# Macaron layer with two routed expert feed-forwards around biased rotary attention

A Trainium2 kernel in Tile, and a series of changes to it. Each change is traced through the code, then its result is given.

The kernel runs a routed expert feed-forward (`part0`), attention over 8 sequences of 256 tokens with 16 heads, and a second routed feed-forward (`part1`). Tokens are handled in 4 blocks of 512; routed rows are scattered to DRAM by Pool, loaded back by expert and scattered again to `ys`. Between `plan = Plan()` and `plan.issue()`, calls are only recorded: `note` stores what each operation needs, `order` picks an issue order with a model of engine times and tile slots, and `issue` emits it. `manual_schedule` holds PE, DVE, ACT and SP to that order, and a loop of `behind` calls chains the Pool instructions. The residual tiles `xb_0` to `xb_3` are written before the plan, and `x1b[b]` reuses them in place.

## The inputs

The reference program's inputs, by name, type and shape:

~~~text
L0_attn_x: float32 [8, 256, 128]
L0_attn_qkv_w: float32 [384, 128]
L0_attn_proj_w: float32 [128, 128]
L0_attn_proj_b: float32 [128]
L0_attn_slopes: float32 [16]
L0_ffn_router_w: float32 [128, 8]
L0_ffn_w1: float32 [8, 128, 352]
L0_ffn_v1: float32 [8, 128, 352]
L0_ffn_w2: float32 [8, 352, 128]
L0_ffn_bias: float32 [128]
~~~

## The kernel

This version passes the check below. Parts that the changes do not touch are left out, as marked.

~~~python
from contextlib import ExitStack, nullcontext
import concourse.bass as bass
import concourse.tile as tile
from concourse import mybir
from concourse.masks import make_identity
from concourse._compat import with_exitstack
F32 = mybir.dt.float32
I32 = mybir.dt.int32
U32 = mybir.dt.uint32
AF = mybir.ActivationFunctionType
ALU = mybir.AluOpType
AX = mybir.AxisListType
P = 128
D = 128
E = 8
F = 352
NB, SEQ = 8, 256
NBLK = 4
TT = 4
TB = TT * P
H, HD = 16, 8
LN_EPS = 1e-5
CUTS = (0, 112, 224)
WW = 2 * F + 3 * D
REG = NB * SEQ + P
NT = (2 * NB * SEQ + E * (P - 1)) // P
SPARE = NT - 2 * NB * SEQ // P
ROWS = E * REG + SPARE * P
RW = D + 2
TOK = NB * SEQ
LOADS = 10
MOST = NT - 3
def full_tiles(blocks):
    return (2 * TB * blocks - E * (P - 1)) // P
# ... lines 35 to 50 left out
):
# ... lines 52 to 54 left out
    const = ctx.enter_context(tc.tile_pool(name="const", bufs=1))
    res = ctx.enter_context(tc.tile_pool(name="res", bufs=1))
    work = ctx.enter_context(tc.tile_pool(name="work", bufs=2))
    PS = bass.MemoryType.PSUM
    ps_a = ctx.enter_context(tc.tile_pool(name="ps_a", bufs=4, space=PS))
    ps_b = ctx.enter_context(tc.tile_pool(name="ps_b", bufs=2, space=PS))
    ps_c = ctx.enter_context(tc.tile_pool(name="ps_c", bufs=1, space=PS))
    dram = ctx.enter_context(tc.tile_pool(name="dram", bufs=1, space=bass.MemoryType.DRAM))
    xs0 = []
    for b in range(NBLK):
        t = res.tile([P, TT, D], F32, tag=f"x0_{b}", name=f"x0_{b}")
# ... lines 66 to 69 left out
    rw = const.tile([P, E], F32, name="rw")
    nc.scalar.dma_start(rw, router_w)
    wall = const.tile([P, E, WW], F32, name="wall")
    hb = const.tile([P, D], F32, name="hb")
    pb = const.tile([P, D], F32, name="pb")
    sl = const.tile([P, H], F32, name="sl")
# ... lines 76 to 85 left out
    qkvT = const.tile([P, 3 * D], F32, name="qkvT")
    pwT = const.tile([P, D], F32, name="pwT")
    cs = const.tile([P, 2, 2, 2, HD], F32, name="cs")
# ... lines 89 to 94 left out
    blank = const.tile([P, SPARE + E, RW], F32, name="blank")
    ident = const.tile([P, P], F32, name="ident")
    make_identity(nc, ident)
    half = const.tile([P, TT], F32, name="half")
    nc.vector.memset(half, -0.5)
    before = const.tile([P, P], F32, name="before")
# ... lines 101 to 105 left out
    ones = const.tile([P, P], F32, name="ones")
    nc.gpsimd.memset(ones, 1.0)
    def counting(shape, pattern, name):
        cf = const.tile(shape, F32, name=name)
        ci = cf.bitcast(I32)
        nc.gpsimd.iota(ci, pattern=pattern, base=0, channel_multiplier=0)
        nc.vector.tensor_copy(cf, ci)
        return cf
# ... lines 114 to 117 left out
    for b in range(NBLK):
        t = const.tile([P, 2, TT, RW], F32, tag=f"rows{b}", name=f"rows{b}")
# ... lines 120 to 127 left out
    upto = const.tile([P, E, E], F32, name="upto")
# ... lines 129 to 133 left out
    mask = const.tile([P, 4], F32, name="mask")
    vpad = [const.tile([P, 2, H, 32], F32, tag=f"vp{i}", name=f"vp{i}") for i in range(3)]
    strip = 3 * P
    alibi = const.tile([P, H, strip], F32, name="alibi")
    def behind(ins, other):
        tc.add_manual_dep(
            ins if isinstance(ins, mybir.Instruction) else ins.ins, other,
            mybir.DependencyInfo(
                mybir.DependencyClass.NoSync, mybir.DependencyReason.DATA
            ),
            reason="in the order of the text",
        )
    def attention_constants(other):
        def late(ins):
            behind(ins, other)
# ... lines 149 to 153 left out
        for b in range(NBLK):
            late(keep(part0, b, xs0[b]))
            yield
        for t in vpad:
# ... lines 158 to 160 left out
        di = work.tile([P, 2 * SEQ], F32, tag="yg", name="di", bufs=4)[:, :strip].bitcast(I32)
# ... lines 162 to 165 left out
        df = work.tile([P, 2 * SEQ], F32, tag="yg", name="df", bufs=4)[:, :strip]
# ... lines 167 to 174 left out
    def run(gen):
        for _ in gen:
            pass
    ENG = mybir.EngineType
    PE, DVE, ACT, POOL, SP = ENG.PE, ENG.DVE, ENG.Activation, ENG.Pool, ENG.SP
    class Root:
        def __init__(self, make, slot=None, bufs=0, bank=False):
            self.make, self.slot, self.bufs, self.bank = make, slot, bufs, bank
            self.tile = None
            self.ops = []
        def real(self):
            if self.tile is None:
                self.tile = self.make()
            return self.tile
    class Late:
        def __init__(self, root, steps=(), region=None):
            self.root, self.steps, self.region = root, steps, region
        def __getitem__(self, idx):
            region = self.region
            if not self.steps:
                region = idx if isinstance(idx, tuple) else (idx,)
            return Late(self.root, self.steps + (("__getitem__", (idx,), {}),), region)
        def view(self, name, *a, **k):
            return Late(self.root, self.steps + ((name, a, k),), self.region)
        def rearrange(self, *a, **k):
            return self.view("rearrange", *a, **k)
        def unsqueeze(self, *a):
            return self.view("unsqueeze", *a)
        def to_broadcast(self, *a):
            return self.view("to_broadcast", *a)
        def bitcast(self, *a):
            return self.view("bitcast", *a)
        def real(self):
            t = self.root.real()
            for name, a, k in self.steps:
                t = getattr(t, name)(*a, **k)
            return t
    def real(x):
        return x.real() if isinstance(x, Late) else x
    def meet(a, b):
        if a is None or b is None:
            return True
        for i, j in zip(a, b):
            ends = []
            for x in (i, j):
                if isinstance(x, int):
                    ends.append((x, x + 1))
                else:
                    ends.append((x.start or 0, 1 << 30 if x.stop is None else x.stop))
            if ends[0][1] <= ends[1][0] or ends[1][1] <= ends[0][0]:
                return False
        return True
    class Op:
        def __init__(self, eng, us, due, lands):
            self.eng, self.us, self.due, self.lands = eng, us, due, lands
            self.calls, self.needs, self.roots = [], set(), []
            self.end = None
    class Plan:
        hop = 0.2
        def __init__(self):
            self.ops, self.one, self.due, self.needs = [], None, 0.0, []
            self.pace = 0.0
            self.slots = {}
        def note(self, eng, us, call, reads, writes, lands=0.0):
            op = self.one
            if op is None or op.calls and op.eng is not eng:
                assert op is None
                op = Op(eng, us, self.due, lands)
                op.needs.update(self.needs)
                self.ops.append(op)
                self.due += self.pace
            elif not op.calls:
                op.eng = eng
            op.calls.append(call)
            for late, writing in [(x, False) for x in reads] + [(x, True) for x in writes]:
                root = late.root
                for other, region, wrote in root.ops:
                    if other is op:
                        continue
                    if root.bank and (other.eng is not eng or wrote != writing):
                        op.needs.add(other)
                    elif (wrote or writing) and meet(region, late.region):
                        op.needs.add(other)
                root.ops.append((op, late.region, writing))
                if root not in op.roots:
                    op.roots.append(root)
            return op
        def group(self, us):
            plan = self
            class Group:
                def __enter__(self):
                    plan.one = Op(None, us, plan.due, 0.0)
                    plan.one.needs.update(plan.needs)
                    plan.ops.append(plan.one)
                    plan.due += plan.pace
                    return plan.one
                def __exit__(self, *_):
                    plan.one = None
            return Group()
        def room(self, op, t):
            wanted = {}
            for root in op.roots:
                if root.placed:
                    continue
                line = self.slots.setdefault(root.slot, [])
                k = len(line) + wanted.get(root.slot, 0) - root.bufs
                wanted[root.slot] = wanted.get(root.slot, 0) + 1
                if k >= len(line):
                    return None
                for o, _, _ in line[k].ops if k >= 0 else ():
                    if o.end is None:
                        return None
                    t = max(t, o.end + o.lands + (0.0 if o.eng is op.eng else self.hop))
            return t
        def order(self):
            unmet, then = {}, {op: [] for op in self.ops}
            ready = {e: {} for e in (PE, DVE, ACT, POOL, SP)}
            free = {e: 0.0 for e in ready}
            for op in self.ops:
                for root in op.roots:
                    root.placed = root.slot is None
                for o in op.needs:
                    then[o].append(op)
                unmet[op] = len(op.needs)
                if not op.needs:
                    ready[op.eng][op] = 0.0
            done = []
            while any(ready.values()):
                best = None
                for e, ops in ready.items():
                    can = []
                    for op, t in ops.items():
                        t = self.room(op, max(t, free[e]))
                        if t is not None:
                            can.append((t, op.due, len(can), op))
                    if can:
                        soon = min(can)[0] + 0.1
                        first = min((c for c in can if c[0] <= soon), key=lambda c: c[1:3])
                        if best is None or first[0] < best[0]:
                            best = first
                assert best is not None, "the plan is stuck"
# ... lines 316 to 333 left out
        def issue(self):
            for op in self.order():
                for call in op.calls:
                    call()
    plan = None
    class Hand:
        def __init__(self, engine, eng, us):
            self.engine, self.eng, self.us = engine, eng, us
        def __getattr__(self, name):
            def call(*a, us=None, lands=0.0, **k):
                f = getattr(self.engine, name)
                if plan is None:
                    return f(*[real(x) for x in a], **{n: real(x) for n, x in k.items()})
                outs = [x for n, x in k.items() if n in ("out", "accum_out")]
                ins = [x for n, x in k.items() if n not in ("out", "accum_out")]
                (ins if "out" in k else outs).extend(a[:1])
                ins.extend(a[1:])
                return plan.note(
                    self.eng, us or self.us,
                    lambda: f(*[real(x) for x in a], **{n: real(x) for n, x in k.items()}),
                    [x for x in ins if isinstance(x, Late)],
                    [x for x in outs if isinstance(x, Late)], lands,
                )
            return call
        def do(self, us, call, reads=(), writes=(), lands=0.0):
            if plan is None:
                return call()
            return plan.note(self.eng, us, call, reads, writes, lands)
    te = Hand(nc.tensor, PE, 0.21)
    ve = Hand(nc.vector, DVE, 0.18)
    sc = Hand(nc.scalar, ACT, 0.3)
    gp = Hand(nc.gpsimd, POOL, 0.7)
    sy = Hand(nc.sync, SP, 0.5)
    def new(pool, shape, dtype, tag, name, bufs=None):
        def make():
            return pool.tile(shape, dtype, tag=tag, name=name, bufs=bufs)
        if plan is None:
            return make()
        return Late(Root(
            make, (pool.name, tag), bufs or pool.bufs, pool in (ps_a, ps_b, ps_c)
        ))
    def held(t):
        return t if isinstance(t, Late) else Late(Root(lambda: t))
    def together(us):
        return plan.group(us) if plan is not None else nullcontext()
    early = True
    def scratch(name):
        if early:
            return new(ps_a, [P, TB], F32, "A", name)
        return new(ps_c, [P, TB], F32, "C", name)
# ... lines 384 to 406 left out
    def ln_apply(xt, n, stats, xn, tag, eng):
        mv, rs = stats
        if eng is sc:
            nb = new(work, [P, TT], F32, "nb", f"nb_{tag}")
            ins = ve.scalar_tensor_tensor(nb, mv[:, :, 0], -1.0, rs, ALU.mult, ALU.mult)
            if plan is None:
                norms.append(ins.ins.name)
        for t in range(n):
            if eng is sc:
                sc.activation(
                    xn[:, t, :], xt[:, t, :], AF.Identity, bias=nb[:, t : t + 1],
                    scale=rs[:, t : t + 1], us=0.3,
                )
            else:
                eng.tensor_scalar(
                    xn[:, t, :], xt[:, t, :], mv[:, t, 0:1], rs[:, t : t + 1],
                    ALU.subtract, ALU.mult, us=0.8 if eng is gp else 0.18,
                )
    def ln_turn(xn, n, xnT, tag):
        pt = scratch(f"lnT_{tag}")[:, : n * P]
        with together(0.14 * n):
            for t in range(n):
                te.transpose(pt[:, t * P : (t + 1) * P], xn[:, t, :], ident)
        sc.copy(xnT, pt, us=0.17 + 0.1 * n)
    placed = set()
    def apart(ins, group):
        tc.declare_no_dep(ins.ins, group=group, reason="rows of their own")
        tc.add_to_no_dep_group(group, ins.ins)
        placed.add(ins.ins.name)
    class Part:
        def __init__(self, i):
            self.i = i
            self.xs = dram.tile([ROWS, RW], F32, tag=f"xs{i}", name=f"xs{i}")
            self.ys = dram.tile([2 * TOK + (SPARE + E) * P, D], F32, tag=f"ys{i}", name=f"ys{i}")
            self.next = regions
            self.taken = work.tile([P, E + 1], F32, tag="taken", name=f"taken{i}", bufs=1)
            nc.vector.memset(self.taken, 0.0)
            self.waves = 0
            self.table, self.over = {}, None
            self.xb, self.sums = {}, {}
            self.sent = []
    boths = []
    for i in range(2):
        t = const.tile([P, TT + 1, E], F32, tag=f"both{i}", name=f"both{i}")
        nc.vector.memset(t[:, TT], 0.0)
        boths.append(t)
    def no_rows(part):
        spare = part.xs[E * REG :, :].rearrange("(n p) d -> p n d", p=P)
        apart(nc.sync.dma_start(spare, blank[:, :SPARE, :]), f"xs{part.i}")
    def route(part, b, xnT, tag):
        pl = scratch(f"rl_{tag}")[:, : TT * E].rearrange("p (t e) -> p t e", e=E)
        with together(0.4):
            for t in range(TT):
                te.matmul(pl[:, t, :], xnT[:, t * P : (t + 1) * P], rw, start=True, stop=True)
        best = new(work, [P, TT, E], F32, "r_best", f"r_best_{tag}")
        whose = new(work, [P, TT, E], U32, "r_whose", f"r_whose_{tag}")
        with together(0.6):
            for t in range(TT):
                ve.max(best[:, t, :], pl[:, t, :])
        with together(0.6):
            for t in range(TT):
                ve.max_index(whose[:, t, :], best[:, t, :], pl[:, t, :])
# ... lines 469 to 480 left out
        ve.tensor_tensor(both[:, :TT], pick[:, 0], pick[:, 1], ALU.add)
        pp = scratch(f"rp_{tag}")[:, : (TT + 1) * E].rearrange("p (t e) -> p t e", e=E)
        with together(0.5):
            te.matmul(pp, before, both, start=True, stop=False)
            for t in range(TT):
                n = TT - t
                te.matmul(
                    pp[:, t + 1 :, :], ones, both[:, t : t + 1, :].to_broadcast([P, n, E]),
                    start=False, stop=(n == 1),
                )
        row = new(work, full, F32, "r_row", f"r_row_{tag}")
        ve.tensor_tensor(
            row, pp[:, :TT, :], part.next.unsqueeze(1).to_broadcast(full), ALU.add
        )
        after_b = new(work, [P, E], F32, "r_next", f"r_next_{tag}", 3)
        ve.tensor_tensor(after_b, pp[:, TT, :], part.next, ALU.add)
        part.next = after_b
        prod = new(work, pair, F32, "r_prod", f"r_prod_{tag}")
        at = new(work, [P, 2, TT], I32, "r_at", f"r_at_{tag}")
        ve.tensor_tensor(prod, pick, row.unsqueeze(1).to_broadcast(pair), ALU.mult)
        def total():
            with nc.allow_low_precision("whole numbers below 2**24"):
                nc.vector.tensor_reduce(real(at), real(prod), AX.X, ALU.add)
        ve.do(0.2, total, [prod], [at])
        sm = new(work, [P, TT], F32, "r_sm", f"r_sm_{tag}")
        ve.tensor_reduce(sm, ex, AX.X, ALU.add)
        ve.reciprocal(sm, sm)
        ve.scalar_tensor_tensor(
            rows[b][:, :, :, D + 1].rearrange("p k t -> p t k"), ex[:, :, 0:2], 0.5,
            sm.unsqueeze(2).to_broadcast([P, TT, 2]), ALU.mult, ALU.mult,
        )
        for t in range(TT):
            for k in range(2):
                def scatter(t=t, k=k):
                    apart(
                        nc.gpsimd.indirect_dma_start(
                            out=part.xs, in_=real(rows[b])[:, k, t, :], in_offset=None,
                            out_offset=bass.IndirectOffsetOnAxis(
                                ap=real(at)[:, k, t : t + 1], axis=0
                            ),
                        ),
                        f"xs{part.i}",
                    )
                op = gp.do(1.27, scatter, [rows[b], at], (), 2.4)
                if plan is not None:
                    part.sent.append(op)
    def ffn_prep(part, b, xt, stats, eng):
        i = part.i
        xnT = new(work, [P, TB], F32, "xnT", f"xnT{i}_{b}")
        xn = rows[b][:, 0, :, 0:D]
        ln_apply(xt, TT, stats, xn, f"f{i}_{b}", eng)
        if eng is sc:
            sc.copy(rows[b][:, 1, :, 0:D], xn, us=0.58)
        else:
            gp.tensor_copy(rows[b][:, 1, :, 0:D], xn, us=1.3)
        ln_turn(xn, TT, xnT, f"f{i}_{b}")
        route(part, b, xnT, f"f{i}_{b}")
    def keep(part, b, xt):
        if part.i == 0:
            xb = new(res, [P, TT, D], F32, f"xb_{b}", f"xb_{b}")
        else:
            xb = x1b[b]
        part.xb[b] = xb
        eng = gp if part.i else ve
        return eng.tensor_tensor(
            xb, xt, hb.unsqueeze(1).to_broadcast([P, TT, D]), ALU.add, us=1.3
        )
    def wave(part, n, last):
        i, w = part.i, part.waves
        part.waves += 1
        tag = f"{i}_{w}"
        def small(name, shape):
            return new(work, shape, F32, f"t_{name}", f"t_{name}{tag}", 1)
        if last:
            free = new(work, [P, E], I32, "t_free", f"t_free{i}", 1)
            ve.tensor_copy(free, part.next)
            for e in range(E):
                def pad(e=e):
                    r = nc.sync.value_load(
                        real(free)[0:1, e : e + 1], min_val=0, max_val=E * REG - P
                    )
                    own = blank[:, SPARE + e, :]
                    apart(nc.sync.dma_start(part.xs[bass.ds(r, P), :], own), f"xs{i}")
                op = sy.do(1.1, pad, [free], (), 2.0)
                if plan is not None:
                    part.sent.append(op)
        cnt = small("cnt", [P, E])
        ve.scalar_tensor_tensor(
            cnt, part.next, 0.0 if last else -float(P), regions, ALU.add, ALU.subtract
        )
        more = small("more", [P, E, 16])
        ve.tensor_tensor(
            more, cnt.unsqueeze(2).to_broadcast([P, E, 16]), steps128,
            ALU.is_gt if last else ALU.is_ge, us=0.25,
        )
        nt = small("nt", [P, E])
        ve.tensor_reduce(nt, more, AX.X, ALU.add, us=0.25)
        taken = part.taken
        left = small("left", [P, E])
        ve.tensor_tensor(left, nt, taken[:, :E], ALU.subtract)
        acc = small("acc", [P, E, E])
        ve.tensor_tensor(acc, upto, left.unsqueeze(1).to_broadcast([P, E, E]), ALU.mult)
        end = small("end", [P, E])
        ve.tensor_reduce(end, acc, AX.X, ALU.add)
        past = small("past", [P, last_wave, E])[:, :n, :]
        wide = [P, n, E]
        ve.tensor_tensor(
            past, tiles[:, :n, :], end.unsqueeze(1).to_broadcast(wide), ALU.is_ge, us=0.3
# ... lines 589 to 622 left out
    class Tiles:
        def __init__(self, part):
            self.part, self.j, self.loaded, self.most = part, 0, 0, MOST
            self.first = 0
            self.xr, self.xT, self.hT, self.w, self.ws = {}, {}, {}, {}, {}
            self.banks, self.exps = (), ()
        def where(self, eng, j, k):
            entry = real(self.part.table[j][0])[:, k]
            return eng.value_load(
                entry, min_val=0, max_val=(E - 1) * WW if k else ROWS - P
            )
# ... lines 634 to 638 left out
                def get(j=j, xr=xr):
                    row = self.where(nc.sync, j, 0)
                    ins = nc.sync.dma_start(real(xr), part.xs[bass.ds(row, P), :])
                    tc.add_to_no_dep_group(f"xs{part.i}", ins.ins)
# ... lines 643 to 647 left out
        def turn_x(self, j):
            pt = new(ps_b, [P, P], F32, "B", f"xT{self.part.i}_{j}")
            op = te.transpose(pt, self.xr[j][:, 0:D], ident, us=0.2)
            self.xT[j] = new(work, [P, P], F32, "xT", f"xTs{self.part.i}_{j}", 3)
            if plan is not None:
                op.needs.update(self.banks)
                op.roots.append(self.xT[j].root)
            sc.copy(self.xT[j], pt, us=0.27)
        def weights(self, j):
            ws = self.ws[j] = new(work, [P, 2 * F], F32, "ws", f"ws{self.part.i}_{j}")
            def get():
                w = self.where(nc.vector, j, 1)
                nc.vector.tensor_copy(real(ws), flat[:, bass.ds(w, 2 * F)])
            ve.do(0.6, get, [self.part.table[j][0]], [ws])
        def hidden(self, j):
# ... lines 663 to 665 left out
            for k, p in enumerate((pg, pv)):
                with together(0.64) as op:
                    for c in range(3):
                        at = k * F + CUTS[c]
# ... lines 670 to 681 left out
            def product():
                w = self.where(nc.tensor, j, 1)
                for c in range(3):
                    nc.tensor.matmul(
                        real(py), real(hT)[:, c, :], flat[:, bass.ds(w + 2 * F + c * D, D)],
                        start=(c == 0), stop=(c == 2),
                    )
# ... lines 689 to 691 left out
            def scatter():
                apart(
                    nc.gpsimd.indirect_dma_start(
                        out=self.part.ys, in_=real(yo), in_offset=None,
                        out_offset=bass.IndirectOffsetOnAxis(
                            ap=real(xr)[:, D : D + 1].bitcast(I32), axis=0
                        ),
                    ),
                    f"ys{i}",
                )
            gp.do(1.27, scatter, [yo, xr], (), 2.4)
        def step(self):
            j = self.j
            self.load(j + LOADS - 4)
            if j < self.most:
                self.turn_x(j)
                self.weights(j)
            if self.first <= j - 3 < self.most:
                self.second(j - 3)
            if self.first <= j - 1 < self.most:
                self.hidden(j - 1)
            self.j += 1
            return self.j < self.most + 3
        def others(self):
            _, (over,) = nc.values_load_multi_w_load_instructions(
                real(self.part.over)[0:1, :], min_val=0, max_val=1
            )
            with tc.If(over, preferred_fallthrough_block=False):
                self.j = self.first = self.most
                self.most = NT
                self.load(NT)
                while self.step():
                    pass
    def ffn_sum(part, b, q=slice(0, 2)):
        i, n = part.i, q.stop - q.start
        tag, bufs = ("et", 8) if i else ("yg", 4)
        yg = []
        for k in range(2):
            t = new(work, [P, 2 * n, D], F32, tag, f"yg{i}_{b}_{q.start}_{k}", bufs)
            ys = part.ys[TOK * k + TB * b :][:TB].rearrange("(s p t) d -> p s t d", p=P, t=2)
            (sc if k and (i or b == 0) else sy).dma_start(
                t.rearrange("p (s t) d -> p s t d", t=2), ys[:, q], us=0.5, lands=3.5
            )
            yg.append(t)
        yield
        xb = part.xb[b][:, 2 * q.start : 2 * q.stop]
        ve.tensor_tensor(yg[0], yg[0], xb, ALU.add, us=0.35 * n)
        ve.tensor_tensor(yg[0], yg[0], yg[1], ALU.add, us=0.35 * n)
        part.sums[b, q.start] = yg[0]
    part0 = Part(0)
    work0 = Tiles(part0)
    done = 0
    for b in range(NBLK):
        ffn_prep(part0, b, xs0[b], ln_stats(xs0[b], TT, f"f0_{b}", sc), sc)
        if b + 1 == NBLK:
            behind(nc.gpsimd.memset(blank, 0.0), powers[-1])
            nc.gpsimd.iota(
                blank[:, :, D : D + 1].bitcast(I32), pattern=[[P, SPARE + E], [0, 1]],
                base=2 * TOK, channel_multiplier=1,
            )
            no_rows(part0)
        n = NT if b + 1 == NBLK else max(full_tiles(b + 1), 0)
        if n > done:
            wave(part0, n - done, b + 1 == NBLK)
            work0.load(LOADS)
            done = n
    constants = attention_constants(part0.tabled)
    part1 = Part(1)
    no_rows(part1)
    while work0.step():
        if work0.j > 3:
            next(constants, None)
    run(constants)
    work0.others()
    plan = Plan()
    part0.xb = {b: held(t) for b, t in part0.xb.items()}
    rows = [held(t) for t in rows]
    boths = [held(t) for t in boths]
    vpad = [held(t) for t in vpad]
    part1.taken = held(part1.taken)
    x1b, x2, an, seqs, scored = {}, {}, {}, {}, {}
    def post1(b, eng, q=slice(0, 2)):
        tag = f"a_{b}_{q.start}"
        n = 2 * (q.stop - q.start)
        for _ in ffn_sum(part0, b, q):
            pass
        x1 = part0.sums[b, q.start]
        st = ln_stats(x1, n, tag, eng)
        xn = new(work, [P, TT, D], F32, "xnT", f"an_{tag}")[:, :n]
        if q.start == 0:
            an[b] = new(work, [P, TB], F32, "anT", f"anT_{b}")
            x1b[b] = part0.xb[b]
        ln_apply(x1, n, st, xn, tag, eng)
        gp.tensor_tensor(
            x1b[b][:, 2 * q.start : 2 * q.stop], x1, pb.unsqueeze(1).to_broadcast([P, n, D]),
            ALU.add, us=0.3 * n + 0.1,
        )
        ln_turn(xn, n, an[b][:, q.start * SEQ : q.stop * SEQ], tag)
    def att_prep(s, eng):
        blk, off = s // 2, (s % 2) * SEQ
        qT = new(work, [P, 4, SEQ], F32, "qT", f"qT_{s}")
        kT = new(work, [P, SEQ], F32, "kT", f"kT_{s}")
        vs = vpad[s % 3]
        seqs[s] = (qT, kT, vs)
        turned = []
        for t in range(2):
            pq = scratch(f"qkv_{s}_{t}")[:, : 3 * D]
            te.matmul(
                pq, an[blk][:, off + t * P : off + (t + 1) * P], qkvT, start=True, stop=True,
                us=0.62,
            )
            qk = new(work, [P, 2, H, HD], F32, "qk", f"qk_{s}_{t}")
            sc.copy(qk, pq[:, : 2 * D].rearrange("p (a h d) -> p a h d", a=2, d=HD), us=0.37)
            sc.copy(
                vs[:, t, :, 0:HD], pq[:, 2 * D :].rearrange("p (h d) -> p h d", d=HD), us=0.2
            )
            t1 = new(work, [P, 2, H, HD], F32, "t1", f"t1_{s}_{t}")
            t2 = new(work, [P, 2, H, HD], F32, "t2", f"t2_{s}_{t}")
            def tab(i, d0, d1):
                return cs[:, t, i, :, d0:d1].unsqueeze(2).to_broadcast([P, 2, H, d1 - d0])
            h2 = HD // 2
            a, c = (0.75, 0.45) if eng is gp else (0.43, 0.2)
            eng.tensor_tensor(t1, qk, tab(0, 0, HD), ALU.mult, us=a)
            eng.tensor_tensor(
                t2[:, :, :, 0:h2], qk[:, :, :, h2:HD], tab(1, 0, h2), ALU.mult, us=c
            )
            eng.tensor_tensor(
                t2[:, :, :, h2:HD], qk[:, :, :, 0:h2], tab(1, h2, HD), ALU.mult, us=c
            )
            eng.tensor_tensor(t1, t1, t2, ALU.add, us=a)
            turned.append(t1)
        pts = [scratch(f"qkT_{s}_{a}")[:, :SEQ] for a in range(2)] if early else None
        if pts is None:
            pt = scratch(f"qkT_{s}")
            pts = pt[:, :SEQ], pt[:, SEQ:]
        with together(0.56):
            for a in range(2):
                for t in range(2):
                    te.transpose(
                        pts[a][:, t * P : (t + 1) * P],
                        turned[t][:, a].rearrange("p h d -> p (h d)"), ident,
                    )
        ve.tensor_copy(kT, pts[1], us=0.42)
        if early:
            for j in range(4):
                sc.activation(qT[:, j, :], pts[0], AF.Copy, scale=mask[:, j : j + 1], us=0.37)
        else:
            qa = new(work, [P, SEQ], F32, "oT", f"qa_{s}")
            sc.copy(qa, pts[0], us=0.37)
            for j in range(4):
                gp.tensor_scalar(qT[:, j, :], qa, mask[:, j : j + 1], None, ALU.mult, us=0.92)
    def group(n, s, j, o, release):
        qT, kT, vs = seqs[s]
        sb = [new(ps_a, [P, 2, SEQ], F32, "A", f"s_{s}_{j}_{i}") for i in range(4)]
        plan.due = n
        with together(1.15) as op:
            for qb in range(2):
                for i in range(4):
                    r = slice(32 * i, 32 * i + 32)
                    te.matmul(
                        sb[i][:, qb, :], qT[r, j, qb * P : (qb + 1) * P], kT[r, :],
                        start=True, stop=True,
                    )
        scored[n] = op
        least = new(work, [P, 2, 4], F32, "least", f"least_{s}_{j}")
        last, ets = [], []
        for i in range(4):
            h = 4 * i + j
            plan.due = n + 0.1 + 0.1 * i
            ex = new(work, [P, 2, SEQ], F32, "wide", f"ex_{s}_{j}_{i}", 8)
            for qb in range(2):
                ve.tensor_tensor_reduce(
                    out=ex[:, qb, :], in0=sb[i][:, qb, :],
                    in1=alibi[:, h, P * (1 - qb) : P * (1 - qb) + SEQ],
                    scale=-1.0, scalar=3.0e38, op0=ALU.add, op1=ALU.min,
                    accum_out=least[:, qb, i : i + 1], us=0.345,
                )
                last.append(sc.activation(
                    ex[:, qb, :], ex[:, qb, :], AF.Exp, bias=least[:, qb, i : i + 1],
                    scale=-1.0, us=0.42,
                ))
            plan.due = n + 0.9 + 0.1 * i
            pt = new(ps_b, [P, 2, SEQ], F32, "B", f"eT_{s}_{j}_{i}")
            with together(0.53):
                for kc in range(2):
                    for qb in range(2):
# ... lines 878 to 886 left out
            ets.append(et)
        plan.due = n + 1.4
        po = new(ps_c, [P, SEQ], F32, "O", f"o_{s}_{j}")
        with together(1.07):
            for kc in range(2):
                for i in range(4):
# ... lines 893 to 897 left out
        sc.copy(og, po, us=0.37)
        plan.due = n + 1.8
        pt = new(ps_c, [P, 2, 4, 32], F32, "O", f"ogT_{s}_{j}")
        with together(0.38):
            for qb in range(2):
                te.transpose(
# ... lines 904 to 912 left out
        return last
    work1 = Tiles(part1)
    def after(s, o):
        blk, t0 = s // 2, (s % 2) * 2
        if t0 == 0:
            x2[blk] = new(res, [P, TT, D], F32, f"x0_{blk}", f"x2_{blk}")
        pt = scratch(f"oT_{s}")[:, :SEQ]
        with together(0.28):
            for qb in range(2):
                te.transpose(pt[:, qb * P : (qb + 1) * P], o[:, qb, :], ident)
        oT = new(work, [P, SEQ], F32, "oT", f"oTs_{s}")
        sc.copy(oT, pt, us=0.37)
        pp = scratch(f"pr_{s}")[:, :SEQ].rearrange("p (q d) -> p q d", d=D)
        with together(0.43):
            for qb in range(2):
                te.matmul(
                    pp[:, qb, :], oT[:, qb * P : (qb + 1) * P], pwT, start=True, stop=True
                )
        ve.tensor_tensor(
            x2[blk][:, t0 : t0 + 2, :], pp, x1b[blk][:, t0 : t0 + 2, :], ALU.add, us=0.42
        )
        if s % 2 == 0:
            return
        b = s // 2
        eng = sc if b + 1 == NBLK else gp
        st = ln_stats(x2[b], TT, f"f1_{b}", eng)
        ffn_prep(part1, b, x2[b], st, eng)
        due = plan.due
        plan.due = len(steps) + 8.0
        keep(part1, b, x2[b])
        plan.due = due
        n = NT if b + 1 == NBLK else full_tiles(b + 1)
        if n > 0:
            wave(part1, n - len(part1.table), b + 1 == NBLK)
    steps = [(s, j) for s in range(NB) for j in range(4)]
    plan.due = -9.0
    post1(0, ve, slice(0, 1))
    att_prep(0, ve)
    early = False
    last, left = (), {}
    for n, (s, j) in enumerate(steps):
        if j == 0:
            o = new(work, [P, 2, D], F32, "o", f"os_{s}", 3)
        last = group(n, s, j, o, ())
        plan.needs = [scored[n]]
        if n == 0:
            plan.due, plan.pace = 0.5, 0.05
            post1(0, gp, slice(1, 2))
            att_prep(1, ve)
        for b in range(1, NBLK):
            if n == max(0, 8 * b - 8):
                plan.due, plan.pace = 8.0 * b - 6, 0.12
                post1(b, gp)
        if j == 0 and 1 < s + 1 < NB:
            plan.due, plan.pace = n + 1.2, 0.08
            att_prep(s + 1, gp)
        plan.needs = []
        if j == 3:
            plan.due, plan.pace = n + 2.2, 0.02 if s + 1 == NB else 0.12
            after(s, o)
        plan.pace = 0.0
    work1.banks, work1.exps = (scored[n],), last
    while True:
        plan.due = len(steps) + 0.35 * work1.j
        if not work1.step():
            break
    begun = len(list(nc.cur_bb.bb.instructions))
    with tc.manual_schedule(engines={PE, DVE, ACT, SP}):
        plan.issue()
    plan = None
    last = None
    for ins in list(nc.cur_bb.bb.instructions)[begun:]:
        if ins.engine == POOL:
            if last is not None:
                behind(ins, last)
            if ins.name not in placed:
                last = ins.name
    work1.others()
    part1.xb = {b: real(t) for b, t in part1.xb.items()}
    ends = [ffn_sum(part1, b) for b in range(NBLK)]
    for e in ends:
        next(e)
    for b, e in enumerate(ends):
        for _ in e:
            pass
        (nc.scalar if b % 2 else nc.sync).dma_start(
            of[:, 2 * b : 2 * b + 2], part1.sums[b, 0].rearrange("p (s t) d -> p s t d", t=2)
        )
def _rope():
    import numpy as np
    inv = (1.0 / 10000.0 ** (np.arange(0, HD, 2, dtype=np.float32) / np.float32(HD))).astype(np.float32)
    fr = (np.arange(SEQ, dtype=np.float32)[:, None] * inv[None, :]).astype(np.float64)
    sin, cos = np.sin(fr), np.cos(fr)
    cos = np.concatenate([cos, cos], axis=1)
    sin = np.concatenate([-sin, sin], axis=1)
    scale = HD ** -0.5
    table = np.stack(
        [np.stack([cos * scale, cos], axis=1), np.stack([sin * scale, sin], axis=1)], axis=1
    )
    return np.ascontiguousarray(table.astype(np.float32))
def kernel(**inputs):
    import numpy as np
    import concourse.bacc as bacc
    from concourse.bass_utils import run_bass_kernel_spmd
    nc = bacc.Bacc("TRN2", target_bir_lowering=False, num_devices=1)
    given = {k: np.asarray(v) for k, v in inputs.items()}
    laid = {
        "x": given["L0_attn_x"],
        "qkv_wT": given["L0_attn_qkv_w"].T,
        "proj_wT": given["L0_attn_proj_w"].T,
        "proj_b": given["L0_attn_proj_b"],
        "slopes": given["L0_attn_slopes"],
        "router_w": given["L0_ffn_router_w"],
        "w1": given["L0_ffn_w1"],
# ... lines 1027 to 1032 left out
    for name, a in laid.items():
        a = np.ascontiguousarray(a)
        arrays[f"in_{name}_dram"] = a
        args.append(
            nc.dram_tensor(
# ... lines 1038 to 1040 left out
    args.append(nc.dram_tensor("out_0_dram", (NB, SEQ, D), F32, kind="ExternalOutput").ap())
    with tile.TileContext(nc) as tc:
        tile_macaron(tc, *args)
    r = run_bass_kernel_spmd(nc, [arrays], core_ids=[0])
    return r.results[0]["out_0_dram"]
~~~

## The check

Each version is built for the chip and then run in the instruction-level simulator with its race detector on. The run must end, and the outputs must be finite and agree with the reference within bounds. A version can fail by a data race (a PSUM bank conflict among them), a semaphore race, a deadlock, NaN or inf, wrong values, a read of memory that it has not written, or a refusal by the build. The simulator fills memory that was never written with NaN and refuses most reads of bytes that still belong to an earlier tile. Tile gives a tile its slot at its first write; tiles of one tag take their slots in the order in which the code first writes them, while other ready work may be reordered; a deadlock over slots is found when the kernel is built.

## Change 1, to the kernel above

~~~diff
--- before.py
+++ after.py
@@ -233,7 +233,6 @@
         hop = 0.2
         def __init__(self):
             self.ops, self.one, self.due, self.needs = [], None, 0.0, []
-            self.pace = 0.0
             self.slots = {}
         def note(self, eng, us, call, reads, writes, lands=0.0):
             op = self.one
@@ -242,7 +241,6 @@
                 op = Op(eng, us, self.due, lands)
                 op.needs.update(self.needs)
                 self.ops.append(op)
-                self.due += self.pace
             elif not op.calls:
                 op.eng = eng
             op.calls.append(call)
@@ -266,7 +264,6 @@
                     plan.one = Op(None, us, plan.due, 0.0)
                     plan.one.needs.update(plan.needs)
                     plan.ops.append(plan.one)
-                    plan.due += plan.pace
                     return plan.one
                 def __exit__(self, *_):
                     plan.one = None
@@ -524,6 +521,7 @@
                 op = gp.do(1.27, scatter, [rows[b], at], (), 2.4)
                 if plan is not None:
                     part.sent.append(op)
+                    plan.due += 0.2
     def ffn_prep(part, b, xt, stats, eng):
         i = part.i
         xnT = new(work, [P, TB], F32, "xnT", f"xnT{i}_{b}")
@@ -536,10 +534,7 @@
         ln_turn(xn, TT, xnT, f"f{i}_{b}")
         route(part, b, xnT, f"f{i}_{b}")
     def keep(part, b, xt):
-        if part.i == 0:
-            xb = new(res, [P, TT, D], F32, f"xb_{b}", f"xb_{b}")
-        else:
-            xb = x1b[b]
+        xb = new(res, [P, TT, D], F32, f"xb_{b}", f"xb{part.i}_{b}")
         part.xb[b] = xb
         eng = gp if part.i else ve
         return eng.tensor_tensor(
@@ -764,7 +759,8 @@
     run(constants)
     work0.others()
     plan = Plan()
-    part0.xb = {b: held(t) for b, t in part0.xb.items()}
+    xb0 = {b: held(t) for b, t in part0.xb.items()}
+    part0.xb = xb0
     rows = [held(t) for t in rows]
     boths = [held(t) for t in boths]
     vpad = [held(t) for t in vpad]
@@ -780,7 +776,7 @@
         xn = new(work, [P, TT, D], F32, "xnT", f"an_{tag}")[:, :n]
         if q.start == 0:
             an[b] = new(work, [P, TB], F32, "anT", f"anT_{b}")
-            x1b[b] = part0.xb[b]
+            x1b[b] = new(res, [P, TT, D], F32, f"xb_{b}", f"x1b_{b}")
         ln_apply(x1, n, st, xn, tag, eng)
         gp.tensor_tensor(
             x1b[b][:, 2 * q.start : 2 * q.stop], x1, pb.unsqueeze(1).to_broadcast([P, n, D]),
@@ -820,6 +816,7 @@
             )
             eng.tensor_tensor(t1, t1, t2, ALU.add, us=a)
             turned.append(t1)
+            plan.due += 0.4
         pts = [scratch(f"qkT_{s}_{a}")[:, :SEQ] for a in range(2)] if early else None
         if pts is None:
             pt = scratch(f"qkT_{s}")
@@ -956,28 +953,28 @@
         last = group(n, s, j, o, ())
         plan.needs = [scored[n]]
         if n == 0:
-            plan.due, plan.pace = 0.5, 0.05
+            plan.due = 0.5
             post1(0, gp, slice(1, 2))
+            plan.due = 1.5
             att_prep(1, ve)
         for b in range(1, NBLK):
             if n == max(0, 8 * b - 8):
-                plan.due, plan.pace = 8.0 * b - 6, 0.12
+                plan.due = 8.0 * b - 4
                 post1(b, gp)
         if j == 0 and 1 < s + 1 < NB:
-            plan.due, plan.pace = n + 1.2, 0.08
+            plan.due = n + 1.5
             att_prep(s + 1, gp)
         plan.needs = []
         if j == 3:
-            plan.due, plan.pace = n + 2.2, 0.02 if s + 1 == NB else 0.12
+            plan.due = n + 3.0
             after(s, o)
-        plan.pace = 0.0
     work1.banks, work1.exps = (scored[n],), last
     while True:
         plan.due = len(steps) + 0.35 * work1.j
         if not work1.step():
             break
     begun = len(list(nc.cur_bb.bb.instructions))
-    with tc.manual_schedule(engines={PE, DVE, ACT, SP}):
+    with tc.manual_schedule(engines={PE, DVE, ACT}):
         plan.issue()
     plan = None
     last = None
~~~

The change replaces `plan.pace` with fixed due times, gives `x1b` and part 1's `xb` tiles of their own under tag `xb_{b}`, and takes SP out of `manual_schedule`. Two things are to be checked: whether `x1b_0` can take its slot without a circular wait on the `slice(1, 2)` read of `part0.xb[0]`, and whether SP's DMAs and `value_load`s stay correctly ordered outside the manual schedule.

`keep(part0, b, xs0[b])` writes `xb0_0` before the plan, in pool `res` with `bufs=1`, tag `xb_0`. Block 0 is read in halves: `slice(0, 1)` takes rows 0:2 and `slice(1, 2)` rows 2:4. The first call now also makes `x1b_0` under that tag, first written by `gp.tensor_tensor`. `held` builds a `Root` with slot `None`, so the line for `xb_0` looks empty to `room`: k = 0 + 0 - 1 = -1, and the write passes. The second half carries `plan.needs = [scored[n]]` with n = 0 and a DMA with `lands=3.5`, so its DVE read is ordered after that write.

The circle closes there. The Pool write waits for the one slot. `xb0_0` holds it until its last read, rows 2:4. The `behind` calls keep later Pool work behind the write, and DVE is under `manual_schedule`, so that read keeps its place behind DVE work that needs this Pool work. One slot, one holder, no release.

SP is no second fault: its DMAs and `value_load`s name tiles and keep their tracked dependencies. Part 1's `xb1_0` comes after both reads of `x1b_0`. The build stops on `x1b_0`.

Verdict: it deadlocks.

Result: the version deadlocked.

~~~text
DeadlockException: Deadlock detected!
Tile x1b_0_2941 (needed by I-2942, InstTensorTensor from kernel.py::350) is waiting for a slot of tag 'xb_0' of pool 'res' (bufs=1); all of that tag's slots are held by xb0_0_1002.
If the tiles on a line above must be live at the same time, raise bufs= for their tag or give some of them another tag.
  line 1039, in kernel: with tile.TileContext(nc) as tc:
~~~

## Change 2, to the kernel above

This one passes the check and is taken as given; a later change starts from it.

~~~diff
--- before.py
+++ after.py
@@ -242,7 +242,6 @@
                 op = Op(eng, us, self.due, lands)
                 op.needs.update(self.needs)
                 self.ops.append(op)
-                self.due += self.pace
             elif not op.calls:
                 op.eng = eng
             op.calls.append(call)
~~~

## Change 3, to the kernel above

This one passes the check and is taken as given; a later change starts from it.

~~~diff
--- before.py
+++ after.py
@@ -961,10 +961,10 @@
             att_prep(1, ve)
         for b in range(1, NBLK):
             if n == max(0, 8 * b - 8):
-                plan.due, plan.pace = 8.0 * b - 6, 0.12
+                plan.due = 8.0 * b - 4
                 post1(b, gp)
         if j == 0 and 1 < s + 1 < NB:
-            plan.due, plan.pace = n + 1.2, 0.08
+            plan.due = n + 1.5
             att_prep(s + 1, gp)
         plan.needs = []
         if j == 3:
~~~

## Change 4, on top of change 2

~~~diff
--- before.py
+++ after.py
@@ -233,7 +233,6 @@
         hop = 0.2
         def __init__(self):
             self.ops, self.one, self.due, self.needs = [], None, 0.0, []
-            self.pace = 0.0
             self.slots = {}
         def note(self, eng, us, call, reads, writes, lands=0.0):
             op = self.one
@@ -265,7 +264,6 @@
                     plan.one = Op(None, us, plan.due, 0.0)
                     plan.one.needs.update(plan.needs)
                     plan.ops.append(plan.one)
-                    plan.due += plan.pace
                     return plan.one
                 def __exit__(self, *_):
                     plan.one = None
@@ -523,6 +521,7 @@
                 op = gp.do(1.27, scatter, [rows[b], at], (), 2.4)
                 if plan is not None:
                     part.sent.append(op)
+                    plan.due += 0.2
     def ffn_prep(part, b, xt, stats, eng):
         i = part.i
         xnT = new(work, [P, TB], F32, "xnT", f"xnT{i}_{b}")
@@ -779,7 +778,7 @@
         xn = new(work, [P, TT, D], F32, "xnT", f"an_{tag}")[:, :n]
         if q.start == 0:
             an[b] = new(work, [P, TB], F32, "anT", f"anT_{b}")
-            x1b[b] = part0.xb[b]
+            x1b[b] = new(res, [P, TT, D], F32, f"xb_{b}", f"x1b_{b}")
         ln_apply(x1, n, st, xn, tag, eng)
         gp.tensor_tensor(
             x1b[b][:, 2 * q.start : 2 * q.stop], x1, pb.unsqueeze(1).to_broadcast([P, n, D]),
@@ -819,6 +818,7 @@
             )
             eng.tensor_tensor(t1, t1, t2, ALU.add, us=a)
             turned.append(t1)
+            plan.due += 0.4
         pts = [scratch(f"qkT_{s}_{a}")[:, :SEQ] for a in range(2)] if early else None
         if pts is None:
             pt = scratch(f"qkT_{s}")
@@ -955,8 +955,9 @@
         last = group(n, s, j, o, ())
         plan.needs = [scored[n]]
         if n == 0:
-            plan.due, plan.pace = 0.5, 0.05
+            plan.due = 0.5
             post1(0, gp, slice(1, 2))
+            plan.due = 1.5
             att_prep(1, ve)
         for b in range(1, NBLK):
             if n == max(0, 8 * b - 8):
~~~

The change removes the remaining uses of `pace` inside `Plan`, adds fixed `due` steps, and makes `x1b[b]` a new `res` tile under tag `xb_{b}`. Two things are to be checked: whether `x1b_0` can get its slot without a circular wait on the `slice(1, 2)` read of `part0.xb[0]`, and whether `order` under the new due times still finds slots for every root.

`xb_0` is written before the plan by `keep(part0, b, xs0[b])`, in `res` with `bufs=1`. The plan reads rows 0:2 in `post1(0, ve, slice(0, 1))` and rows 2:4 in `post1(0, gp, slice(1, 2))`. Between them stands the Pool `gp.tensor_tensor` that first writes the new `x1b_0`, also tag `xb_0`. It needs only the first half's sum. The read of rows 2:4 needs `scored[0]` and a DMA with `lands=3.5`, so `order` emits the write first.

The write needs the tag's single slot. The slot is freed by the last read of `xb_0`, rows 2:4 on DVE. The `behind` calls keep later Pool work behind the write, and `manual_schedule` lists DVE, so the read stays behind DVE work that needs this Pool work. The wait is circular with 1 slot and 1 holder.

Under the new due times `order` itself does not stop here: `pace` is still assigned but nothing reads it, and `room` ignores `due`. It sees no holder, because `held` leaves the slot `None` and the line is empty, so k = -1. The plan admits a tile that the real pool cannot place.

Verdict: it deadlocks.

Result: the version deadlocked.

~~~text
DeadlockException: Deadlock detected!
Tile x1b_0_2941 (needed by I-2942, InstTensorTensor from kernel.py::350) is waiting for a slot of tag 'xb_0' of pool 'res' (bufs=1); all of that tag's slots are held by xb_0_1002.
If the tiles on a line above must be live at the same time, raise bufs= for their tag or give some of them another tag.
  line 1042, in kernel: with tile.TileContext(nc) as tc:
~~~

## Change 5, on top of change 3

~~~diff
--- before.py
+++ after.py
@@ -233,7 +233,6 @@
         hop = 0.2
         def __init__(self):
             self.ops, self.one, self.due, self.needs = [], None, 0.0, []
-            self.pace = 0.0
             self.slots = {}
         def note(self, eng, us, call, reads, writes, lands=0.0):
             op = self.one
@@ -242,7 +241,6 @@
                 op = Op(eng, us, self.due, lands)
                 op.needs.update(self.needs)
                 self.ops.append(op)
-                self.due += self.pace
             elif not op.calls:
                 op.eng = eng
             op.calls.append(call)
@@ -266,7 +264,6 @@
                     plan.one = Op(None, us, plan.due, 0.0)
                     plan.one.needs.update(plan.needs)
                     plan.ops.append(plan.one)
-                    plan.due += plan.pace
                     return plan.one
                 def __exit__(self, *_):
                     plan.one = None
@@ -524,6 +521,7 @@
                 op = gp.do(1.27, scatter, [rows[b], at], (), 2.4)
                 if plan is not None:
                     part.sent.append(op)
+                    plan.due += 0.2
     def ffn_prep(part, b, xt, stats, eng):
         i = part.i
         xnT = new(work, [P, TB], F32, "xnT", f"xnT{i}_{b}")
@@ -536,10 +534,7 @@
         ln_turn(xn, TT, xnT, f"f{i}_{b}")
         route(part, b, xnT, f"f{i}_{b}")
     def keep(part, b, xt):
-        if part.i == 0:
-            xb = new(res, [P, TT, D], F32, f"xb_{b}", f"xb_{b}")
-        else:
-            xb = x1b[b]
+        xb = new(res, [P, TT, D], F32, f"xb_{b}", f"xb{part.i}_{b}")
         part.xb[b] = xb
         eng = gp if part.i else ve
         return eng.tensor_tensor(
@@ -780,7 +775,7 @@
         xn = new(work, [P, TT, D], F32, "xnT", f"an_{tag}")[:, :n]
         if q.start == 0:
             an[b] = new(work, [P, TB], F32, "anT", f"anT_{b}")
-            x1b[b] = part0.xb[b]
+            x1b[b] = new(res, [P, TT, D], F32, f"xb_{b}", f"x1b_{b}")
         ln_apply(x1, n, st, xn, tag, eng)
         gp.tensor_tensor(
             x1b[b][:, 2 * q.start : 2 * q.stop], x1, pb.unsqueeze(1).to_broadcast([P, n, D]),
@@ -820,6 +815,7 @@
             )
             eng.tensor_tensor(t1, t1, t2, ALU.add, us=a)
             turned.append(t1)
+            plan.due += 0.4
         pts = [scratch(f"qkT_{s}_{a}")[:, :SEQ] for a in range(2)] if early else None
         if pts is None:
             pt = scratch(f"qkT_{s}")
@@ -956,8 +952,9 @@
         last = group(n, s, j, o, ())
         plan.needs = [scored[n]]
         if n == 0:
-            plan.due, plan.pace = 0.5, 0.05
+            plan.due = 0.5
             post1(0, gp, slice(1, 2))
+            plan.due = 1.5
             att_prep(1, ve)
         for b in range(1, NBLK):
             if n == max(0, 8 * b - 8):
@@ -968,16 +965,15 @@
             att_prep(s + 1, gp)
         plan.needs = []
         if j == 3:
-            plan.due, plan.pace = n + 2.2, 0.02 if s + 1 == NB else 0.12
+            plan.due = n + 3.0
             after(s, o)
-        plan.pace = 0.0
     work1.banks, work1.exps = (scored[n],), last
     while True:
         plan.due = len(steps) + 0.35 * work1.j
         if not work1.step():
             break
     begun = len(list(nc.cur_bb.bb.instructions))
-    with tc.manual_schedule(engines={PE, DVE, ACT, SP}):
+    with tc.manual_schedule(engines={PE, DVE, ACT}):
         plan.issue()
     plan = None
     last = None
~~~

The change removes `pace` in favour of fixed due times, allocates `x1b` and part 1's `xb` as new tiles under tag `xb_{b}`, and drops SP from `manual_schedule`. Two things are to be checked: whether SP's loads and pads keep a valid order against the `part.xs` scatters, and whether `x1b_0`'s first write can wait for every read of `part0.xb[0]` without blocking those reads.

Scatters and pads into `part.xs` go through `apart`, which calls `declare_no_dep` and then joins the group. The load in `get` only calls `add_to_no_dep_group`, so it is not itself declared free of the scatters and pads before it. Each pad's `value_load` reads `free`, which DVE writes first. These dependencies are recorded on instructions and tiles, not on SP's place in a manual order, so SP's loads and pads stay ordered.

Tag `xb_0` in `res` has one slot, held by `xb0_0` from `keep(part0, b, xs0[b])`. Block 0 alone is summed in halves. `post1(0, ve, slice(0, 1))` reads rows 0:2 and then writes `x1b_0` on Pool; `post1(0, gp, slice(1, 2))` reads rows 2:4 only after `scored[0]` and a DMA with `lands=3.5`. `held` hides `xb0_0` from `room`, whose k is -1, so the write is emitted first.

That write waits for the slot, the slot waits for the read of rows 2:4, the `behind` calls keep later Pool work behind the write, and `manual_schedule` keeps that DVE read behind DVE work that needs this Pool work. Nothing frees the single slot, and the build finds a deadlock.

Verdict: it deadlocks.

Result: the version deadlocked.

~~~text
DeadlockException: Deadlock detected!
Tile x1b_0_2941 (needed by I-2942, InstTensorTensor from kernel.py::350) is waiting for a slot of tag 'xb_0' of pool 'res' (bufs=1); all of that tag's slots are held by xb0_0_1002.
If the tiles on a line above must be live at the same time, raise bufs= for their tag or give some of them another tag.
  line 1038, in kernel: with tile.TileContext(nc) as tc:
~~~
